# A change to a kernel

A Trainium2 kernel in raw Bass. Each change is traced through the code before it is run; then its result is given, and at the end why.

## The inputs

The reference program's inputs, by name, type and shape:

~~~text
x: float32 [64, 128, 256]
ctx_1024: float32 [64, 128, 256]
L0_attn_in_proj_w: float32 [1288, 256]
L0_attn_conv_w: float32 [768, 1, 4]
L0_attn_conv_b: float32 [768]
L0_attn_norm_w: float32 [512]
L0_attn_out_proj_w: float32 [256, 512]
L0_attn_dt_bias: float32 [8]
L0_attn_A_log: float32 [8]
L0_attn_D_param: float32 [8]
L0_xattn_Wq: float32 [256, 256]
L0_xattn_bq: float32 [256]
L0_xattn_Wk: float32 [256, 256]
L0_xattn_bk: float32 [256]
L0_xattn_Wv: float32 [256, 256]
L0_xattn_bv: float32 [256]
L0_xattn_Wo: float32 [256, 256]
L0_xattn_bo: float32 [256]
L0_ffn_wf: float32 [256, 256]
L0_ffn_uf: float32 [256, 256]
L0_ffn_bf: float32 [256]
L0_ffn_wi: float32 [256, 256]
L0_ffn_ui: float32 [256, 256]
L0_ffn_bi: float32 [256]
L0_ffn_wc: float32 [256, 256]
L0_ffn_uc: float32 [256, 256]
L0_ffn_bc: float32 [256]
L0_ffn_wo: float32 [256, 256]
L0_ffn_uo: float32 [256, 256]
L0_ffn_bo: float32 [256]
L0_ffn_in_c: float32 [256]
L1_attn_w_q: float32 [256, 256]
L1_attn_w_k: float32 [256, 64]
L1_attn_w_v: float32 [256, 64]
L1_attn_w_o: float32 [256, 256]
L1_attn_g: float32 [256]
L1_xattn_Wq: float32 [256, 256]
L1_xattn_bq: float32 [256]
L1_xattn_Wk: float32 [256, 256]
L1_xattn_bk: float32 [256]
L1_xattn_Wv: float32 [256, 256]
L1_xattn_bv: float32 [256]
L1_ffn_gate_w: float32 [8, 256]
L1_ffn_lb_bias: float32 [8]
L1_ffn_expert_gate_w: float32 [8, 128, 256]
L1_ffn_expert_up_w: float32 [8, 128, 256]
L1_ffn_expert_down_w: float32 [8, 256, 128]
L1_ffn_shared_gate_w: float32 [256, 256]
L1_ffn_shared_up_w: float32 [256, 256]
L1_ffn_shared_down_w: float32 [256, 256]
~~~

## The kernel

This version passes the check below. Parts that the changes do not touch are left out, as marked.

~~~python
from contextlib import ExitStack, contextmanager
import numpy as np
import concourse.bass as bass
from concourse import mybir
P = 128
D = 256
DI = 512
NH = 8
HD = 64
CONV = 4
XBC = DI + 2 * P
HEADS = 16
DH = 16
KV = 4
E = 8
# ... lines 16 to 24 left out
ds = bass.ds
# ... lines 26 to 28 left out
PAIRS = E * (E - 1) // 2
# ... lines 30 to 33 left out
def constant_table():
# ... lines 35 to 48 left out
    t[:, C_IOTA:C_IOTA + E] = E - np.arange(E)
# ... lines 50 to 54 left out
    pairs = np.array([(E - 1 - j, E - 1 - i) for j in range(E) for i in range(j)])
# ... lines 56 to 58 left out
SIGNALS = {
# ... lines 60 to 63 left out
    "steps": """
        p_stats p_chain p_xn p_tr p_xnT p_dt p_min p_act p_nd p_cum p_cumT p_kept p_stored
    """.split(),
    "layer0": """
        m_shift m_guess m_n1 m_n2 m_n3 m_n4 m_n5 m_n6 m_n7 m_n8 m_n9 m_n10 m_n11
        c_shift c_guess c_n1 c_n2 c_n3 c_n4 c_n5 c_n6 c_n7 c_n8 c_n9 c_n10 c_n11
        r_shift r_guess r_n1 r_n2 r_n3 r_n4 r_n5 r_n6 r_n7 r_n8 r_n9 r_n10 r_n11
        m_cur m_xn m_tr m_xnT m_xbc m_raw m_tap m_conv2 m_conv m_z m_ztanh m_zg m_xtanh m_xbcs
        m_xtr m_g m_xt m_xdt m_xd m_gm m_cum m_rel m_exp m_M m_y m_yx m_y2 m_ss m_seed m_rs
        m_ytr m_yhi m_ylo m_out m_x1 c_stats c_aggr c_seed c_rs c_xn c_ctx c_x1b c_tr c_hi c_lo c_q
        c_kv c_kb c_qb c_v c_rot c_cos c_qr c_qtr c_kT c_qT c_sc c_max c_exp c_ptr c_pt c_pv
        c_rec c_rinv c_rtr c_rT c_o c_ohi c_olo c_proj c_x2 r_stats r_aggr r_seed r_rs r_xn r_tr r_xnT r_fi
        r_tfi r_go r_tg r_xo r_store r_a r_b r_d
    """.split(),
    "between": """
        w1_load0 w1_load1 w1_load2 w1_load3 w1_load4 w1_load5 w1_load6 w1_load7 w1_scaled w1_tr w1_hi w1_lo b_v b_vrow b_gate l1_small
        l1_wg l1_whi l1_wlo
    """.split(),
    "layer1": """
        s_shift s_guess s_n1 s_n2 s_n3 s_n4 s_n5 s_n6 s_n7 s_n8 s_n9 s_n10 s_n11
# ... lines 84 to 90 stand in the diff
    """.split(),
    "route": """
        w2_load0 w2_load1 w2_load2 w2_load3 w2_load4 w2_load5 w2_load6 w2_load7 w2_scaled w2_tr w2_hi w2_lo
        w3_load0 w3_load1 w3_load2 w3_load3 w3_load4 w3_load5 w3_load6 w3_load7 w3_scaled w3_tr w3_hi w3_lo
        t_table t_chain t_sig t_hot t_tiles t_prefix t_rank t_sums t_tot t_owner t_ownT
    """.split(),
    "experts": """
        f_xn f_tr f_hi f_lo f_gu f_tanh f_tg f_h f_htr f_hhi f_hlo f_acc f_x6
        f_put0 f_put1 f_put2 f_put3 f_put4 f_put5 f_put6 f_put7
        k_row0 k_row1 k_row2 k_row3 k_row4 k_row5 k_row6 k_row7 k_tr k_hi k_lo k_gu k_tanh k_tg k_h k_htr k_hhi
        sp_passed pool_passed k_hlo k_acc k_y k_put0 k_put1 k_put2 k_put3 k_put4 k_put5 k_put6 k_put7
    """.split(),
}
def decoder(nc, args, xo_dram, cum_dram, table, out):
    (x, ctx, in_proj, conv_w, conv_b, norm_w, out_proj, dt_bias, A_log, D_param,
     c_Wq, c_bq, c_Wk, c_bk, c_Wv, c_bv, c_Wo, c_bo,
     wf, uf, bf, wi, ui, bi, wc, uc, bc, wo, uo, bo, in_c,
     s_wq, s_wk, s_wv, s_wo, s_g, d_Wq, d_bq, d_Wk, d_bk, d_Wv, d_bv,
     gate_w, lb_bias, e_gate, e_up, e_down, sh_gate, sh_up, sh_down) = args
    NB = x.shape[0]
    NT = NB * E
    with ExitStack() as stack:
        def sb(name, shape, dt=F32):
            return stack.enter_context(nc.sbuf_tensor(name, shape, dt))
        S = {name: stack.enter_context(nc.semaphore(name))
             for name in ["const_loaded"] + [f"x_loaded{c}" for c in range(8)]}
# ... lines 117 to 124 left out
        bank = [stack.enter_context(nc.psum_tensor(f"bank{k}", [P, 512], F32)) for k in range(8)]
        def past(count):
            return not isinstance(count, int) or count > 0
        def live(b):
            return not isinstance(b, int) or 0 <= b < NB
        def tile(dram, b):
            return dram[b] if isinstance(b, int) else dram[ds(b, 1)].rearrange("o t d -> t (o d)")
# ... lines 132 to 157 left out
        ident = const[:, C_ID:C_ID + P]
# ... lines 159 to 162 left out
        TAB = 3 * NH + 2
        tab = sb("tab", [P, NB * TAB])
        tab3 = tab[:, :].rearrange("p (b n) -> p b n", n=TAB)
# ... lines 166 to 183 left out
        w_gate = sb("w_gate", [P, 2, E])
# ... lines 185 to 202 left out
        lbb = small_cols("lbb", E)
# ... lines 204 to 219 left out
        def weights(pre, scratch, jobs):
# ... lines 221 to 225 left out
            def tensor(e):
                scaled = 0
                for j, (_, n, _, _, sc) in enumerate(jobs):
# ... lines 229 to 233 left out
                    for c in range(n // P):
                        last = e.transpose(bank[j % 4][:, c * P:c * P + P],
                                           stages[j % STAGES][:, c * P:c * P + P], ident)
# ... lines 237 to 291 left out
        def row_statistics(e, pre, b, src, cols, ready, factor=1.0, add=EPS):
# ... lines 293 to 333 left out
        with phase("consts") as block:
# ... lines 335 to 344 left out
            def _(e):
# ... lines 346 to 348 left out
                for c in range(2):
                    last = e.transpose(bank[4][:, c * NH:c * NH + NH], dt_stage[:, c * P:c * P + P],
                                       ident[0:NH, 0:NH])
# ... lines 352 to 410 left out
        with phase("steps") as block:
# ... lines 412 to 418 left out
            def _(e):
# ... lines 420 to 445 left out
                def norm(b, k):
                    if past(b - 3): e.wait_ge(S["p_tr"], b - 3)
                    e.tensor_scalar(pxn[k], x_res[:, ds(b * D, D)], tab[:, ds(b * TAB + 3 * NH, 1)],
                                    tab[:, ds(b * TAB + 3 * NH + 1, 1)], ALU.subtract, ALU.mult)\
# ... lines 450 to 470 left out
            def _(e):
                def transposes(b, k):
                    e.wait_ge(S["p_xn"], b + 1)
                    if past(b - 3): e.wait_ge(S["p_xnT"], b - 3)
                    for c in range(2):
                        last = e.transpose(bank[k][:, c * P:c * P + P], pxn[k][:, c * P:c * P + P], ident)
                    last.then_inc(S["p_tr"], 1)
                def dt_of(b, k):
                    e.wait_ge(S["p_xnT"], b + 1)
                    for c in range(2):
                        last = e.matmul(dt_bank[:, ds(b * NH, NH)], pxT[k][:, c * P:c * P + P], w_dt[:, c, :],
# ... lines 482 to 501 left out
            def _(e):
                def copy(b, k):
                    e.wait_ge(S["p_tr"], b + 1)
                    if past(b - 3): e.wait_ge(S["p_dt"], b - 3)
                    e.activation(pxT[k], bank[k][:, 0:D], ACT.Copy).then_inc(S["p_xnT"], 1)
                for k in range(4):
                    copy(k, k)
                with e.Fori(1, NB // 4) as quarter:
                    for k in range(4):
                        copy(4 * quarter + k, k)
# ... lines 512 to 528 left out
        m_yT = wr(2 * DI).rearrange("p (s k t) -> p s k t", s=2, k=4)
        m_Gm = wk(P)
        cur = tiny[:, 0:TAB]
        c_dec, c_dt = cur[:, NH:2 * NH], cur[:, 2 * NH:3 * NH]
        m_ss_, m_xh_, m_t_, m_r_ = (tiny[:, 26 + k:27 + k] for k in range(4))
        c_cols, r_cols = stat_cols(32), stat_cols(68)
        c_xn_ = wk(D)
        c_ctx_ = wk(D)
        c_T = wr(4 * D).rearrange("p (s k t) -> p s k t", s=2, k=4)
        c_qk = wk(2 * D)
        c_rot_ = wk(2 * D)
        c_qT = wk(2 * D).rearrange("p (o k t) -> p o k t", o=2, k=2)
        c_kT_ = wk(D).rearrange("p (k t) -> p k t", k=2)
        VX = 2 * DH
        c_vx = wk(HEADS * VX)
        c_P = [wk(512), wk(512)]
        c_PT = wk(4 * 512)
        c_rT_ = wk(D)
        c_o_ = layer0_weights.enter_context(nc.sbuf_tensor("c_o_", [P, D], F32))[:, :]
        c_oT = wr(2 * D).rearrange("p (s k t) -> p s k t", s=2, k=2)
        r_xn_ = wk(D)
# ... lines 550 to 556 stand in the diff
                if past(4 * b + 2 * pair): e.wait_ge(S[pre + "_exp"], 4 * b + 2 * pair)
                for blk in range(2):
                    for odd in range(2):
                        c = (2 * blk + odd) * P
                        for g in (2 * pair, 2 * pair + 1):
                            mm = e.matmul(sc_banks[g % 2][:, c:c + P], qT[32 * g:32 * g + 32, odd, blk, :],
                                          kT[32 * g:32 * g + 32, blk, :], start=True, stop=True)
                            if 2 * blk + odd == 3:
                                mm.then_inc(S[pre + "_sc"], 1)
            def maximum(e, b, g):
                e.wait_ge(S[pre + "_sc"], 4 * b + g + 1)
                e.tensor_reduce(a_nm[:, 4 * g:4 * g + 4], sc_banks[g % 2][:, :].rearrange("p (h k) -> p h k", k=P),
                                AX.X, ALU.max, negate=True).then_inc(S[pre + "_max"], 1)
            def exponents(e, b, g):
                e.wait_ge(S[pre + "_max"], 4 * b + g + 1)
                if past(4 * b + g - 1): e.wait_ge(S[pre + "_ptr"], 4 * b + g - 1)
                if g == 0 and past(b): e.wait_ge(S[pre + "_rinv"], b)
                for blk in range(2):
                    for odd in range(2):
                        h, c = head_cols(blk, odd, g), 2 * blk + odd
                        last = e.activation(Pb[g % 2][:, c * P:c * P + P], sc_banks[g % 2][:, c * P:c * P + P], ACT.Exp,
                                            bias=a_nm[:, 4 * g + c:4 * g + c + 1], accum_out=a_sum[:, h:h + 1])
                last.then_inc(S[pre + "_exp"], 1)
            def inverse(e, b):
                e.wait_ge(S[pre + "_exp"], 4 * b + 4)
                if past(b): e.wait_ge(S[pre + "_rtr"], b)
                e.reciprocal(a_ri, a_sum).then_inc(S[pre + "_rec"], 1)
                e.wait_ge(S[pre + "_rec"], b + 1)
                e.tensor_copy(a_wide.rearrange("p (h d) -> p h d", d=DH),
                              a_ri.unsqueeze(2).to_broadcast([P, HEADS, DH])).then_inc(S[pre + "_rinv"], 1)
            def turn(e, b, g):
                e.wait_ge(S[pre + "_exp"], 4 * b + g + 1)
# ... lines 589 to 597 stand in the diff
                if past(b): e.wait_ge(S[pre + "_pv"], b)
                e.activation(PT[:, 512 * g:512 * g + 512], pt_bank[:, :], ACT.Copy).then_inc(S[pre + "_pt"], 1)
# ... lines 600 to 609 stand in the diff
            def take_inverse(e, b):
                e.wait_ge(S[pre + "_rtr"], b + 1)
# ... lines 612 to 618 stand in the diff
                    for odd in range(2):
                        c = (2 * blk + odd) * P
                        for g in range(4):
                            v0 = kv_of(head_cols(blk, odd, g)) * VX - odd * DH
                            last = e.matmul(o_bank[32 * g:32 * g + 32, blk * P:blk * P + P], vx[:, v0:v0 + VX],
                                            PT[:, 512 * g + c:512 * g + c + P], start=odd == 0, stop=odd == 1)
                last.then_inc(S[pre + "_pv"], 1)
            def normalise(e, b, o_):
                e.wait_ge(S[pre + "_pv"], b + 1)
                e.wait_ge(S[pre + "_rT"], b + 1)
                if past(b): e.wait_ge(S[pre + "_ohi"], b)
                e.tensor_tensor(o_, o_bank[:, 0:D], rT, ALU.mult).then_inc(S[pre + "_o"], 1)
            return dict(scores=scores, maximum=maximum, exponents=exponents, inverse=inverse, turn=turn, take=take,
# ... lines 632 to 638 stand in the diff
                def load_sums(b):
                    if past(b): e.wait_ge(S["m_y"], 2 * b)
                    if past(b): e.wait_ge(S["m_ss"], b)
                    src = cum_dram[b] if isinstance(b, int) else cum_dram[ds(b, 1)].rearrange("o n -> (o n)")
                    e.dma_start(m_E.rearrange("p h t -> p (h t)"), src.partition_broadcast(P))\
                        .then_inc(S["m_cum"], 16)
                def load_context(b):
                    if past(b): e.wait_ge(S["c_tr"], b)
                    e.dma_start(c_ctx_, tile(ctx, b)).then_inc(S["c_ctx"], 16)
                def store_output(b):
                    e.wait_ge(S["r_xo"], b + 1)
                    e.dma_start(tile(xo_dram, b), r_xo_[:, :]).then_inc(S["r_store"], 16)
                def step(i):
                    b = i
                    if live(b):
                        load_sums(b)
                    b = i - 4
                    if live(b):
                        store_output(b)
                    b = i
# ... lines 659 to 663 left out
            def _(e):
                def m_transpose(b):
                    e.wait_ge(S["m_xn"], b + 1)
                    if past(b): e.wait_ge(S["m_yx"], b)
                    for c in range(2):
                        last = e.transpose(bank[0][:, c * P:c * P + P], m_xn_[:, c * P:c * P + P], ident)
# ... lines 670 to 682 left out
                def m_tokens(b):
                    e.wait_ge(S["m_xbcs"], b + 1)
                    for j in range(4):
                        last = e.transpose(bank[1][:, j * P:j * P + P], m_acc[:, j, :], ident)
# ... lines 687 to 698 left out
                def m_turn(b):
                    e.wait_ge(S["m_y2"], b + 1)
                    e.wait_ge(S["m_xt"], b + 1)
                    for c in range(4):
                        last = e.transpose(bank[1][:, c * P:c * P + P], m_y_[:, c * P:c * P + P], ident)
# ... lines 704 to 708 left out
                def c_transpose(b):
# ... lines 710 to 712 left out
                    for c in range(4):
                        src = (c_xn_ if c < 2 else c_ctx_)[:, (c % 2) * P:(c % 2) * P + P]
                        last = e.transpose(bank[3][:, c * P:c * P + P], src, ident)
# ... lines 716 to 722 left out
                def c_turn_qk(b):
                    e.wait_ge(S["c_qr"], b + 1)
                    for c in range(4):
                        last = e.transpose(bank[3][:, c * P:c * P + P], c_rot_[:, c * P:c * P + P], ident)
# ... lines 727 to 730 left out
                def r_transpose(b):
# ... lines 732 to 734 left out
                    for c in range(2):
                        last = e.transpose(bank[7][:, c * P:c * P + P], r_xn_[:, c * P:c * P + P], ident)
# ... lines 737 to 969 left out
            def _(e):
# ... lines 971 to 975 left out
                def m_current(b):
                    if past(b): e.wait_ge(S["m_rel"], 2 * b)
                    if past(b): e.wait_ge(S["m_xdt"], b)
                    e.tensor_scalar(cur, tab[:, ds(b * TAB, TAB)], 1.0, None, ALU.mult).then_inc(S["m_cur"], 1)
                    e.wait_ge(S["m_cur"], b + 1)
                    if past(b): e.wait_ge(S["m_tr"], b)
                    apply_norm("m", b, m_xn_, x_res[:, ds(b * D, D)], cur[:, 3 * NH:3 * NH + 1],
# ... lines 983 to 1037 left out
                def m_residual(b):
                    e.wait_ge(S["m_out"], b + 1)
                    e.wait_ge(S["m_rs"], b + 1)
                    e.scalar_tensor_tensor(out=x_res[:, ds(b * D, D)], in0=bank[2][:, 0:D], scalar=m_r_, in1=x_res[:, ds(b * D, D)],
                                           op0=ALU.mult, op1=ALU.add).then_inc(S["m_x1"], 1)
                def c_norm(b):
                    e.wait_ge(S["c_rs"], b + 1)
                    if past(b): e.wait_ge(S["c_tr"], b)
                    apply_norm("c", b, c_xn_, x_res[:, ds(b * D, D)], c_cols[1][:, 0:1], c_cols[5])
# ... lines 1047 to 1058 left out
                def c_residual(b):
                    e.wait_ge(S["c_proj"], b + 1)
                    e.wait_ge(S["c_x1b"], b + 1)
                    e.tensor_tensor(x_res[:, ds(b * D, D)], bank[6][:, D:2 * D], x_res[:, ds(b * D, D)], ALU.add).then_inc(S["c_x2"], 1)
                def r_norm(b):
                    e.wait_ge(S["r_rs"], b + 1)
                    if past(b): e.wait_ge(S["r_tr"], b)
                    apply_norm("r", b, r_xn_, x_res[:, ds(b * D, D)], r_cols[1][:, 0:1], r_cols[5])
# ... lines 1067 to 1078 left out
                def step(i):
# ... lines 1080 to 1092 left out
                    if live(b):
                        row_statistics(e, "c", b, x_res[:, ds(b * D, D)], c_cols, ("m_x1", b + 1))
# ... lines 1095 to 1121 left out
                    if live(b):
                        c_residual(b)
                        row_statistics(e, "r", b, x_res[:, ds(b * D, D)], r_cols, ("c_x2", b + 1))
# ... lines 1125 to 1158 left out
            def _(e):
# ... lines 1160 to 1177 left out
                def add_bias(b):
                    e.wait_ge(S["c_xn"], b + 1)
                    e.tensor_tensor(x_res[:, ds(b * D, D)], x_res[:, ds(b * D, D)], bo2_row, ALU.add).then_inc(S["c_x1b"], 1)
# ... lines 1181 to 1213 left out
        gate_stage = work[0:E, 1280:1280 + D]
# ... lines 1215 to 1221 left out
        with phase("between") as block:
            @block.sync
            def _(e):
                for dst, src in ((qkv_stage[:, :, 0:D], s_wq.rearrange("(k p) n -> p k n", p=P)),
# ... lines 1226 to 1231 left out
                                 (dbv_row, d_bv.partition_broadcast(P)), (lbb, lb_bias.partition_broadcast(P)),
# ... lines 1233 to 1237 left out
            def _(e):
                w1[1](e)
                e.wait_ge(S["l1_small"], 160)
                for c in range(2):
                    last = e.transpose(bank[4][:, c * E:c * E + E], gate_stage[:, c * P:c * P + P], ident[0:E, 0:E])
# ... lines 1243 to 1246 left out
            def _(e):
                w1[2](e)
                e.wait_ge(S["w1_tr"], len(jobs1) + 1)
                e.activation(w_gate[:, :, :], bank[4][:, 0:2 * E].rearrange("p (k n) -> p k n", k=2), ACT.Copy)\
# ... lines 1251 to 1255 left out
            def _(e):
                e.wait_ge(S["l1_small"], 160)
                for k in range(2):
                    e.tensor_tensor(so_stage[:, k, k * P:k * P + P], so_stage[:, k, k * P:k * P + P], ident, ALU.add)
# ... lines 1260 to 1272 left out
        s_T = wr(2 * D).rearrange("p (s k t) -> p s k t", s=2, k=2)
        NR = D + 2 * KV * DH
        s_qr_ = wk(NR)
        s_qT_ = wk(2 * D).rearrange("p (o k t) -> p o k t", o=2, k=2)
        s_kT_ = wk(P)
        s_vx = wk(KV * VX)
        s_P = [wk(512), wk(512)]
        s_PT = wk(4 * 512)
        s_rT_ = wk(D)
        s_o_ = wk(D)
        s_oT = wr(2 * D).rearrange("p (s k t) -> p s k t", s=2, k=2)
        s_cols, d_cols, g_cols = stat_cols(20), stat_cols(32), stat_cols(44)
        d_xn_ = wk(D)
        d_ctx_ = wk(D)
        d_T = wk(2 * D).rearrange("p (k t) -> p k t", k=4)
        d_qkT = wk(4 * P).rearrange("p (k t) -> p k t", k=4)
        d_v_ = wk(D)
        d_P_ = wk(P)
        d_PT = wk(P)
        d_mx, d_nm, d_sum, d_ri = (tiny[:, 56 + k:57 + k] for k in range(4))
        g_xn_ = wk(D)
# ... lines 1294 to 1300 stand in the diff
        with phase("layer1") as block:
            @block.sync
            def _(e):
                def load_output(b):
                    if past(b): e.wait_ge(S["s_u"], b)
                    e.dma_start(s_xo_, tile(xo_dram, b)).then_inc(S["s_xo"], 16)
                def load_context(b):
                    if past(b): e.wait_ge(S["d_tr"], b)
                    e.dma_start(d_ctx_, tile(ctx, b)).then_inc(S["d_ctx"], 16)
                def step(i):
                    b = i
                    if live(b):
                        load_output(b)
                    b = i - 2
                    if live(b):
                        load_context(b)
                pipeline(e, 2, step)
            @block.tensor
            def _(e):
                def s_transpose(b):
                    e.wait_ge(S["s_xn"], b + 1)
                    if past(b): e.wait_ge(S["s_qT"], 2 * b)
                    for c in range(2):
                        last = e.transpose(bank[0][:, c * P:c * P + P], s_xn_[:, c * P:c * P + P], ident)
# ... lines 1325 to 1328 left out
                def s_turn_qk(b):
                    e.wait_ge(S["s_qr"], 2 * b + 2)
                    e.wait_ge(S["s_v"], b + 1)
                    for c in range(3):
                        last = e.transpose(bank[0][:, c * P:c * P + P], s_qr_[:, c * P:c * P + P], ident)
                    last.then_inc(S["s_qtr"], 1)
                def s_out(b):
                    e.wait_ge(S["s_olo"], b + 1)
                    project(e, bank[1][:, D:2 * D], s_oT, w_so, 2, 0, D).then_inc(S["s_proj"], 1)
                def d_transpose(b):
                    e.wait_ge(S["d_xn"], b + 1)
                    e.wait_ge(S["d_ctx"], 16 * (b + 1))
                    if past(b): e.wait_ge(S["d_qk_sb"], b)
                    for c in range(4):
                        src = (d_xn_ if c < 2 else d_ctx_)[:, (c % 2) * P:(c % 2) * P + P]
                        last = e.transpose(bank[5][:, c * P:c * P + P], src, ident)
                    last.then_inc(S["d_tr"], 1)
                def d_project(b):
                    e.wait_ge(S["d_xcT"], b + 1)
                    for c in range(4):
                        last = project32_T(e, bank[5][:, c * P:c * P + P], d_T[:, 2 * (c // 2):2 * (c // 2) + 2, :],
# ... lines 1350 to 1355 stand in the diff
                    e.wait_ge(S["d_v"], b + 1)
                    for k in range(2):
                        last = e.matmul(bank[6][:, 0:P], d_qkT[:, k, :], d_qkT[:, 2 + k, :], start=k == 0, stop=k == 1)
                    last.then_inc(S["d_sc"], 1)
                def d_turn(b):
                    e.wait_ge(S["d_exp"], b + 1)
                    e.transpose(bank[6][:, 0:P], d_P_, ident).then_inc(S["d_ptr"], 1)
                def d_values(b):
                    e.wait_ge(S["d_pt"], b + 1)
                    e.matmul(bank[6][:, 0:D], d_PT, d_v_, start=True, stop=True).then_inc(S["d_pv"], 1)
# ... lines 1366 to 1387 stand in the diff
                        att1["turn_inverse"](e, b)
                    b = i - 4
                    if live(b):
                        d_turn(b)
                    b = i - 1
                    if live(b):
                        s_turn_qk(b)
                    b = i - 3
                    if live(b):
                        d_transpose(b)
                    b = i - 1
                    if live(b):
                        att1["scores"](e, b, 0)
# ... lines 1401 to 1406 stand in the diff
                    b = i - 1
                    if live(b):
                        att1["turn"](e, b, 0)
                        att1["scores"](e, b, 1)
                    b = i
                    if live(b):
                        s_transpose(b)
                    b = i - 1
                    if live(b):
                        att1["turn"](e, b, 1)
                    b = i - 2
                    if live(b):
                        s_out(b)
                    b = i
                    if live(b):
                        s_project(b)
# ... lines 1423 to 1431 stand in the diff
                pipeline(e, 6, step)
            @block.scalar
            def _(e):
                def copy(ready, count, dst, src, done, free=None):
                    if past(count): e.wait_ge(S[ready], count)
                    if free and past(free[1]): e.wait_ge(S[free[0]], free[1])
                    e.activation(dst, src, ACT.Copy).then_inc(S[done], 1)
                def blocks(bk, n):
                    return bank[bk][:, 0:n * P].rearrange("p (k t) -> p k t", k=n)
                def s_tanh(b):
                    e.wait_ge(S["s_u"], b + 1)
                    e.activation(s_h_, s_h_, ACT.Tanh).then_inc(S["s_h"], 1)
                def s_values(b):
                    e.wait_ge(S["s_qr"], 2 * b + 2)
                    if past(b): e.wait_ge(S["s_pv"], b)
                    e.activation(s_vx.rearrange("p (h d) -> p h d", d=VX)[:, :, 0:DH], bank[0][:, D + KV * DH:NQ].rearrange("p (h d) -> p h d", d=DH),
                                 ACT.Copy).then_inc(S["s_v"], 1)
                def s_heads(b):
                    e.wait_ge(S["s_qtr"], b + 1)
                    if past(4 * b): e.wait_ge(S["s_sc"], 4 * b)
                    e.activation(s_kT_, bank[0][:, D:D + P], ACT.Copy).then_inc(S["s_kT"], 1)
                    for odd, mask in enumerate(s_masks):
                        e.activation(s_qT_[:, odd], blocks(0, 2), ACT.Copy, scale=mask).then_inc(S["s_qT"], 1)
# ... lines 1455 to 1460 left out
                    last.then_inc(S["d_qk_sb"], 1)
                def d_exp(b):
                    e.wait_ge(S["d_nmax"], b + 1)
                    if past(b): e.wait_ge(S["d_ptr"], b)
                    if past(b): e.wait_ge(S["d_rinv"], b)
                    e.activation(d_P_, bank[6][:, 0:P], ACT.Exp, scale=1.0 / float(np.sqrt(D)), bias=d_nm,
                                 accum_out=d_sum).then_inc(S["d_exp"], 1)
                def step(i):
                    b = i - 5
                    if live(b):
                        d_exp(b)
                    b = i - 2
                    if live(b):
                        s_values(b)
                    b = i - 3
                    if live(b):
                        att1["take_inverse"](e, b)
                    b = i - 5
                    if live(b):
                        copy("d_ptr", b + 1, d_PT, bank[6][:, 0:P], "d_pt", ("d_pv", b))
# ... lines 1481 to 1489 stand in the diff
                    b = i - 3
                    if live(b):
                        copy("s_o", b + 1, s_oT[:, 0], s_o_.rearrange("p (k t) -> p k t", k=2), "s_ohi", ("s_proj", b))
                    b = i - 2
                    if live(b):
                        att1["exponents"](e, b, 0)
                        att1["exponents"](e, b, 1)
                    b = i - 4
                    if live(b):
                        d_heads(b)
                    b = i - 2
                    if live(b):
                        att1["take"](e, b, 0)
                    b = i - 1
                    if live(b):
                        copy("s_tr", b + 1, s_T[:, 0], blocks(0, 2), "s_hi", ("s_qkv", b))
                    b = i - 2
                    if live(b):
                        att1["exponents"](e, b, 2)
                        att1["exponents"](e, b, 3)
# ... lines 1510 to 1514 left out
                    if live(b):
                        copy("d_vmm", b + 1, d_v_, bank[6][:, 0:D], "d_v", ("d_pv", b))
                pipeline(e, 7, step)
            @block.vector
            def _(e):
# ... lines 1520 to 1530 left out
                def s_join(b):
                    e.wait_ge(S["s_h"], b + 1)
                    e.tensor_tensor(x_res[:, ds(b * D, D)], s_h_, x_res[:, ds(b * D, D)], ALU.add).then_inc(S["s_x3"], 1)
                    stats("s", b, x_res[:, ds(b * D, D)], s_cols, ("s_x3", b + 1), 1.0 + EPS32, EPS * EPS32)
# ... lines 1535 to 1552 left out
                def s_residual(b):
                    e.wait_ge(S["s_proj"], b + 1)
                    e.wait_ge(S["s_xn"], b + 1)
                    e.tensor_tensor(x_res[:, ds(b * D, D)], bank[1][:, D:2 * D], x_res[:, ds(b * D, D)], ALU.add).then_inc(S["s_x4"], 1)
                    stats("d", b, x_res[:, ds(b * D, D)], d_cols, ("s_x4", b + 1))
                def d_maximum(b):
                    e.wait_ge(S["d_sc"], b + 1)
                    if past(b): e.wait_ge(S["d_nmax"], b)
                    e.tensor_reduce(d_mx, bank[6][:, 0:P], AX.X, ALU.max).then_inc(S["d_max"], 1)
                    e.wait_ge(S["d_max"], b + 1)
                    if past(b): e.wait_ge(S["d_exp"], b)
                    e.tensor_scalar(d_nm, d_mx, -1.0 / float(np.sqrt(D)), None, ALU.mult).then_inc(S["d_nmax"], 1)
                def d_residual(b):
                    e.wait_ge(S["d_exp"], b + 1)
                    if past(b): e.wait_ge(S["d_x5"], b)
                    e.reciprocal(d_ri, d_sum).then_inc(S["d_rinv"], 1)
                    e.wait_ge(S["d_pv"], b + 1)
                    e.wait_ge(S["d_x4b"], b + 1)
                    e.wait_ge(S["d_rinv"], b + 1)
                    e.scalar_tensor_tensor(out=x_res[:, ds(b * D, D)], in0=bank[6][:, 0:D], scalar=d_ri,
                                           in1=x_res[:, ds(b * D, D)], op0=ALU.mult, op1=ALU.add).then_inc(S["d_x5"], 1)
                    stats("g", b, x_res[:, ds(b * D, D)], g_cols, ("d_x5", b + 1))
                def g_norm(b):
                    e.wait_ge(S["g_rs"], b + 1)
                    e.tensor_scalar(tab[:, ds(b * TAB + 3 * NH, 1)], g_cols[1][:, 0:1], 1.0, None, ALU.mult)
                    e.tensor_scalar(tab[:, ds(b * TAB + 3 * NH + 1, 1)], g_cols[5], 1.0, None, ALU.mult)
# ... lines 1579 to 1585 stand in the diff
                    if live(b):
                        normed("s", b, s_xn_, x_res[:, ds(b * D, D)], s_cols, "s_tr", b)
                    b = i - 1
                    if live(b):
                        s_head(b)
                    b = i - 3
                    if live(b):
                        att1["maximum"](e, b, 2)
                        att1["maximum"](e, b, 3)
                    b = i - 2
                    if live(b):
                        lo("s_", b, s_T[:, 1], blocks(0, 2), s_T[:, 0])
                    b = i - 3
                    if live(b):
                        att1["take_by_vector"](e, b, 1)
# ... lines 1601 to 1607 stand in the diff
                    if live(b):
                        att1["inverse"](e, b)
                        att1["take_by_vector"](e, b, 3)
                    b = i - 2
                    if live(b):
                        s_rotary(b)
                    b = i - 5
                    if live(b):
                        d_maximum(b)
                    b = i - 1
                    if live(b):
                        s_join(b)
                    b = i - 4
                    if live(b):
                        normed("d", b, d_xn_, x_res[:, ds(b * D, D)], d_cols, "d_tr", b)
                    b = i - 3
                    if live(b):
                        att1["normalise"](e, b, s_o_)
                    b = i - 2
                    if live(b):
                        att1["maximum"](e, b, 0)
                        att1["maximum"](e, b, 1)
                    b = i - 6
                    if live(b):
                        g_norm(b)
                    b = i - 5
                    if live(b):
                        d_residual(b)
                    b = i - 3
                    if live(b):
                        lo("s_o", b, s_oT[:, 1], s_o_.rearrange("p (k t) -> p k t", k=2), s_oT[:, 0])
                pipeline(e, 8, step)
            @block.gpsimd
            def _(e):
                e.memset(blank, 0.0).then_inc(S["blank_ready"], 1)
                e.wait_ge(S["blank_ready"], 1)
                e.iota(blank[:, 0, 2 * D + 2:2 * D + 3].bitcast(I32), [[0, 1]], base=TOKENS, channel_multiplier=1)\
                    .then_inc(S["blank_ready"], 1)
                e.wait_ge(S["blank_ready"], 2)
                for k in range(4):
                    e.dma_start(slots.rearrange("(s k p) d -> k p s d", k=4, p=P)[k],
                                blank.to_broadcast([P, BLANKS // 4, ROW])).then_inc(S["blank"], 16)
                def newton(pre, b, cols):
                    rsqrt_newton(e, pre, b, cols[3], cols[4], cols[5])
                def add_bias(b):
                    e.wait_ge(S["d_xn"], b + 1)
                    e.tensor_tensor(x_res[:, ds(b * D, D)], x_res[:, ds(b * D, D)], dbv_row, ALU.add).then_inc(S["d_x4b"], 1)
                def step(i):
                    b = i - 5
                    if live(b):
                        newton("s", b, s_cols)
# ... lines 1659 to 1670 left out
        for r in range(2):
            jobs2 += [(sh_gate[r * P:(r + 1) * P, :], D, to(w_gu, (16 + 2 * r) * P), 1.0, None),
                      (sh_up[r * P:(r + 1) * P, :], D, to(w_gu, (17 + 2 * r) * P), 1.0, None),
                      (sh_down[r * P:(r + 1) * P, :], D, to(w_dn[:, :, E:E + 2, :], r * P), 1.0, None)]
        jobs3 = []
        for x_ in range(E):
# ... lines 1677 to 1683 left out
        def by_tile(a):
            return a.rearrange("p (b e) -> p b e", e=E)
# ... lines 1686 to 1701 left out
        t_sums, t_mean = wk(2 * E), wk(2 * E)
# ... lines 1703 to 1705 left out
        logits = tab3[:, :, 0:E]
        SPARE = 16 * PAIRS
        with phase("route") as block:
# ... lines 1709 to 1715 left out
            def _(e):
# ... lines 1717 to 1732 left out
                e.matmul(bank[5][:, SPARE:SPARE + 2 * E], const[:, C_ONE:C_ONE + P], t_sums, start=True, stop=True)\
                    .then_inc(S["t_tot"], 1)
                e.wait_ge(S["t_owner"], 1)
                for c in range(2):
                    last = e.transpose(bank[6][0:1, c * P:c * P + SLOTS], t_owner[0:SLOTS, c:c + 1], ident[0:SLOTS, 0:SLOTS])
# ... lines 1738 to 1744 left out
            def _(e):
# ... lines 1746 to 1751 left out
                def wide(a):
                    return a.unsqueeze(2).to_broadcast([P, NB, E])
                def across(a):
                    return a.unsqueeze(1).to_broadcast([P, NB, E])
                def first_of_max(s_, max_, key_, first_):
                    link(e.tensor_reduce(max_, s_, AX.X, ALU.max))
                    link(e.tensor_tensor(t_tmp, s_, wide(max_), ALU.is_equal))
                    link(e.tensor_tensor(t_tmp, t_tmp, across(const[:, C_IOTA:C_IOTA + E]), ALU.mult))
# ... lines 1760 to 1812 left out
                link(e.tensor_reduce(t_sums[:, 0:E], t_s.rearrange("p b e -> p e b"), AX.X, ALU.add))
                e.tensor_reduce(t_sums[:, E:2 * E], t_mask.rearrange("p b e -> p e b"), AX.X, ALU.add).then_inc(S["t_sums"], 1)
                w3[3](e)
                e.wait_ge(S["t_tot"], 1)
                link(e.tensor_scalar(t_mean[:, E:2 * E], bank[5][:, SPARE + E:SPARE + 2 * E], 1.0, None, ALU.max))
                link(e.reciprocal(t_mean[:, E:2 * E], t_mean[:, E:2 * E]))
                link(e.scalar_tensor_tensor(out=t_mean[:, 0:E], in0=bank[5][:, SPARE:SPARE + E], scalar=0.5,
                                            in1=t_mean[:, E:2 * E], op0=ALU.mult, op1=ALU.mult))
                for c, key in enumerate((t_upper, t_lower)):
                    link(e.tensor_tensor(t_tmp, across(const[:, C_IOTA:C_IOTA + E]), wide(key), ALU.is_equal))
                    link(e.tensor_tensor(t_tmp, t_tmp, across(t_mean[:, 0:E]), ALU.mult))
                    link(e.tensor_reduce(where[:, :, c], t_tmp, AX.X, ALU.add))
                e.wait_ge(S["t_ownT"], 1)
                for c in range(2):
                    e.tensor_scalar(owner.rearrange("p (s c) -> p c s", c=2)[:, c], bank[6][0:1, c * P:c * P + SLOTS],
                                    float(D * (E - 2 + c)), None, ALU.add)
# ... lines 1829 to 1839 left out
        def rounds(e, n, ring, lag, step, ahead=None):
            first = -(-(lag + ring) // ring) * ring
            def one(h, k):
                def stage(back, do):
# ... lines 1844 to 1846 left out
                    if not isinstance(h, int) or 0 <= i < n:
# ... lines 1848 to 1858 left out
        def used(count, n):
            return not isinstance(count, int) or count >= n
        RF, RK = 8, 8
        LF, LK = 5, 7
        with phase("experts") as block:
            @block.sync
            def _(e):
                for r in range(RF):
                    e.wait_ge(S[f"f_put{r}"], 16 * (NB // RF))
                def load(i, r, turn):
# ... lines 1869 to 1872 left out
                    src = src[i] if isinstance(i, int) else src[ds(i, 1)].rearrange("o p d -> p (o d)")
# ... lines 1874 to 1878 left out
            def _(e):
                def transpose(i, r, turn):
                    q = r % 2
                    e.wait_ge(S["f_xn"], i + 1)
                    if used(i, 2): e.wait_ge(S["f_lo"], i - 1)
                    for c in range(2):
                        last = e.transpose(bank[6 + q][:, c * P:c * P + P], f_row[:, r, c * P:c * P + P], ident)
                    last.then_inc(S["f_tr"], 1)
# ... lines 1887 to 1891 left out
                def turned(i, r, turn):
# ... lines 1893 to 1895 left out
                    for j in range(2):
                        last = e.transpose(bank[2 + q][:, j * P:j * P + P], f_h_[q][:, j, :], ident)
                    last.then_inc(S["f_htr"], 1)
                def down(i, r, turn):
# ... lines 1900 to 1902 left out
                    for j in range(2):
                        last = mm3(e, bank[4 + q][:, 0:D], (f_hT[q][:, 0, j, :], f_hT[q][:, 1, j, :]),
                                   (w_dn[:, 0, E + j, :], w_dn[:, 1, E + j, :]), j == 0, j == 1)
# ... lines 1906 to 1913 left out
                def k_transpose(i, r, turn):
# ... lines 1915 to 1917 left out
                    for c in range(2):
                        last = e.transpose(bank[6 + q][:, c * P:c * P + P], k_row[:, r, c * P:c * P + P], ident)
                    last.then_inc(S["k_tr"], 1)
                column = {}
                def columns(h, k):
                    first = RK * h + k - 6
                    a, z = (first, first + 6) if not isinstance(h, int) else (max(first, 0), min(first + 6, SLOTS))
                    if isinstance(h, int) and a >= z:
                        return
                    n = 2 * 6 if not isinstance(h, int) else 2 * (z - a)
                    got = nc.values_load_multi_w_load_instructions(
                        owner[0:1, ds(2 * a, n)], engines=[mybir.EngineType.PE], min_val=0, max_val=(E - 1) * D,
                        skip_runtime_bounds_check_because="an expert's number times D")[1]
                    skip = 0 if not isinstance(h, int) else a - first
                    for m, value in enumerate(got):
                        column[(k - 6 + skip + m // 2) % RK, m % 2] = value
                def k_up(i, r, turn):
# ... lines 1935 to 1937 left out
                    for x_ in range(2):
                        of = ds(column[r, x_], 2 * P)
# ... lines 1940 to 1943 left out
                def k_turned(i, r, turn):
# ... lines 1945 to 1947 left out
                    for x_ in range(2):
                        last = e.transpose(bank[2 + q][:, x_ * P:x_ * P + P], f_h_[q][:, x_, :], ident)
                    last.then_inc(S["k_htr"], 1)
                def k_down(i, r, turn):
# ... lines 1952 to 1954 left out
                    for x_ in range(2):
                        of = ds(column[r, x_], D)
# ... lines 1957 to 2014 left out
            def _(e):
                def norm(i, r, turn):
                    if used(i, RF):
                        e.wait_ge(S[f"f_put{r}"], 16 * turn)
                    e.tensor_scalar(f_row[:, r, 0:D], x_res[:, ds(i * D, D)], tab[:, ds(i * TAB + 3 * NH, 1)],
                                    tab[:, ds(i * TAB + 3 * NH + 1, 1)], ALU.subtract, ALU.mult)
                    src = where[:, i] if isinstance(i, int) else where[:, ds(i, 1)].rearrange("p o f -> p (o f)")
# ... lines 2022 to 2042 left out
                def finish(i, r, turn):
                    e.wait_ge(S["f_acc"], i + 1)
                    e.tensor_tensor(f_row[:, r, D:2 * D], bank[4 + r % 2][:, 0:D], x_res[:, ds(i * D, D)], ALU.add)\
# ... lines 2046 to 2132 left out
~~~

## The check

Each version is built for the chip and then run in the instruction-level simulator with its race detector on. The run must end, and the outputs must be finite and agree with the reference within bounds. A version can fail by a data race, a semaphore race, a deadlock, NaN or inf, wrong values, a read of memory that it has not written, or a refusal by the build. The simulator fills memory that was never written with NaN and refuses most reads of bytes that still belong to an earlier tile.

## Change 1, to the kernel above

~~~diff
--- before.py
+++ after.py
@@ -84,7 +84,7 @@
         d_shift d_guess d_n1 d_n2 d_n3 d_n4 d_n5 d_n6 d_n7 d_n8 d_n9 d_n10 d_n11
         g_shift g_guess g_n1 g_n2 g_n3 g_n4 g_n5 g_n6 g_n7 g_n8 g_n9 g_n10 g_n11
         blank_ready blank s_xo s_u s_h s_x3 s_stats s_aggr s_seed s_rs s_xn s_tr s_hi s_lo s_qkv s_qr s_v s_qtr s_kT
-        s_qT s_sc s_max s_exp s_ptr s_pt s_pv s_rec s_rinv s_rtr s_rT s_o s_ohi s_olo s_proj s_x4
+        s_qT s_sc s_max s_exp s_ptr s_pt s_ptv s_pv s_rec s_rinv s_rtr s_rT s_o s_ohi s_olo s_proj s_x4
         d_stats d_aggr d_seed d_rs d_xn d_ctx d_x4b d_tr d_xcT d_qk d_vmm d_qk_sb d_v d_sc d_max
         d_nmax d_exp d_ptr d_pt d_pv d_rinv d_x5 g_stats g_aggr g_seed g_rs g_xn g_tr g_xnT g_lg
         g_sum
@@ -550,7 +550,21 @@
         r_T = wk(D).rearrange("p (k t) -> p k t", k=2)
         def head_cols(blk, odd, g):
             return blk * NH + 2 * g + odd
-        def attention_stage(pre, qT, kT, vx, kv_of, Pb, PT, rT, sc_banks, pt_bank, o_bank, o_free):
+        def attention_stage(pre, qT, kT, vx, kv_of, Pb, PT, rT, sc_banks, pt_banks, o_bank, o_free):
+            two = len(pt_banks) == 2
+            pt_bank = pt_banks[0]
+            def taken(e, b, g):
+                if two:
+                    n = 2 * b + g // 2
+                    if past(n): e.wait_ge(S[pre + ("_ptv" if g % 2 else "_pt")], n)
+                elif past(4 * b + g):
+                    e.wait_ge(S[pre + "_pt"], 4 * b + g)
+            def all_taken(e, b):
+                if two:
+                    e.wait_ge(S[pre + "_pt"], 2 * b + 2)
+                    e.wait_ge(S[pre + "_ptv"], 2 * b + 2)
+                else:
+                    e.wait_ge(S[pre + "_pt"], 4 * b + 4)
             def scores(e, b, pair):
                 e.wait_ge(S[pre + "_kT"], b + 1)
                 e.wait_ge(S[pre + "_qT"], 2 * b + 2)
@@ -589,9 +603,9 @@
                 if g == 0:
                     e.wait_ge(S[pre + "_v"], b + 1)
                     if past(b): e.wait_ge(S[pre + "_rT"], b)
-                if past(4 * b + g): e.wait_ge(S[pre + "_pt"], 4 * b + g)
+                taken(e, b, g)
                 for h in range(4):
-                    last = e.transpose(pt_bank[:, h * P:h * P + P], Pb[g % 2][:, h * P:h * P + P], ident)
+                    last = e.transpose(pt_banks[g % len(pt_banks)][:, h * P:h * P + P], Pb[g % 2][:, h * P:h * P + P], ident)
                 last.then_inc(S[pre + "_ptr"], 1)
             def take(e, b, g):
                 e.wait_ge(S[pre + "_ptr"], 4 * b + g + 1)
@@ -600,10 +614,10 @@
             def take_by_vector(e, b, g):
                 e.wait_ge(S[pre + "_ptr"], 4 * b + g + 1)
                 if past(b): e.wait_ge(S[pre + "_pv"], b)
-                e.tensor_copy(PT[:, 512 * g:512 * g + 512], pt_bank[:, :]).then_inc(S[pre + "_pt"], 1)
+                e.tensor_copy(PT[:, 512 * g:512 * g + 512], pt_banks[-1][:, :]).then_inc(S[pre + "_ptv"], 1)
             def turn_inverse(e, b):
                 e.wait_ge(S[pre + "_rinv"], b + 1)
-                e.wait_ge(S[pre + "_pt"], 4 * b + 4)
+                taken(e, b, 4)
                 for blk in range(2):
                     last = e.transpose(pt_bank[:, blk * P:blk * P + P], a_wide[:, blk * P:blk * P + P], ident)
                 last.then_inc(S[pre + "_rtr"], 1)
@@ -612,7 +626,7 @@
                 if past(b): e.wait_ge(S[pre + "_o"], b)
                 e.activation(rT, pt_bank[:, 0:D], ACT.Copy).then_inc(S[pre + "_rT"], 1)
             def values(e, b):
-                e.wait_ge(S[pre + "_pt"], 4 * b + 4)
+                all_taken(e, b)
                 e.wait_ge(S[pre + "_v"], b + 1)
                 if past(b): e.wait_ge(S[o_free], b)
                 for blk in range(2):
@@ -632,7 +646,7 @@
                         take_by_vector=take_by_vector,
                         turn_inverse=turn_inverse, take_inverse=take_inverse, values=values, normalise=normalise)
         att0 = attention_stage("c", c_qT, c_kT_, c_vx, lambda h: h, c_P, c_PT, c_rT_,
-                               [bank[3], bank[4]], bank[5], bank[6], "c_x2")
+                               [bank[3], bank[4]], [bank[5]], bank[6], "c_x2")
         with phase("layer0") as block:
             @block.sync
             def _(e):
@@ -1294,7 +1308,7 @@
         g_T = wk(D)
         g_mr = tiny[:, 60:62]
         att1 = attention_stage("s", s_qT_, s_kT_.unsqueeze(1).to_broadcast([P, 2, P]), s_vx, lambda h: h % KV,
-                               s_P, s_PT, s_rT_, [bank[2], bank[3]], bank[4], bank[1], "s_x4")
+                               s_P, s_PT, s_rT_, [bank[2], bank[3]], [bank[4], bank[7]], bank[1], "s_x4")
         slots = nc.dram_tensor("pair_rows", (BLANKS * P, ROW), F32, kind="Internal").ap()
         wpos[0] = WORK - ROW
         blank = wk(ROW).unsqueeze(1)
@@ -1350,6 +1364,7 @@
                                            w_dq if c < 2 else w_dk, (c % 2) * P)
                     last.then_inc(S["d_qk"], 1)
                     if past(b): e.wait_ge(S["d_x5"], b)
+                    if past(b - 1): e.wait_ge(S["g_lg"], b - 1)
                     project32(e, bank[6][:, 0:D], d_T[:, 2:4, :], w_dv, 2, 0, D).then_inc(S["d_vmm"], 1)
                 def d_scores(b):
                     e.wait_ge(S["d_qk_sb"], b + 1)
@@ -1366,22 +1381,20 @@
                 def g_transpose(b):
                     e.wait_ge(S["g_xn"], b + 1)
                     if past(b): e.wait_ge(S["g_lg"], b)
+                    e.wait_ge(S["d_x5"], min(b + 2, NB) if isinstance(b, int) else b + 2)
                     for c in range(2):
-                        last = e.transpose(bank[7][:, c * P:c * P + P], g_xn_[:, c * P:c * P + P], ident)
+                        last = e.transpose(bank[6][:, D + c * P:D + c * P + P], g_xn_[:, c * P:c * P + P], ident)
                     last.then_inc(S["g_tr"], 1)
                 def g_logits(b):
                     e.wait_ge(S["g_xnT"], b + 1)
                     for c in range(2):
-                        last = e.matmul(bank[7][:, D:D + E], g_T[:, c * P:c * P + P], w_gate[:, c, :],
+                        last = e.matmul(bank[6][:, D:D + E], g_T[:, c * P:c * P + P], w_gate[:, c, :],
                                         start=c == 0, stop=c == 1)
                     last.then_inc(S["g_sum"], 1)
                 def step(i):
                     b = i - 4
                     if live(b):
                         d_scores(b)
-                    b = i - 6
-                    if live(b):
-                        g_transpose(b)
                     b = i - 2
                     if live(b):
                         att1["values"](e, b)
@@ -1401,6 +1414,10 @@
                     b = i - 4
                     if live(b):
                         d_values(b)
+                    b = i - 5
+                    if live(b):
+                        g_transpose(b)
+                        g_logits(b)
                     b = i - 3
                     if live(b):
                         d_project(b)
@@ -1423,9 +1440,6 @@
                     b = i - 1
                     if live(b):
                         att1["turn"](e, b, 2)
-                    b = i - 6
-                    if live(b):
-                        g_logits(b)
                     b = i - 1
                     if live(b):
                         att1["turn"](e, b, 3)
@@ -1481,9 +1495,9 @@
                     b = i - 2
                     if live(b):
                         s_heads(b)
-                    b = i - 7
-                    if live(b):
-                        copy("g_tr", b + 1, g_T, bank[7][:, 0:D], "g_xnT", ("g_sum", b))
+                    b = i - 6
+                    if live(b):
+                        copy("g_tr", b + 1, g_T, bank[6][:, D:2 * D], "g_xnT", ("g_sum", b))
                     b = i - 4
                     if live(b):
                         copy("d_tr", b + 1, d_T, blocks(5, 4), "d_xcT", ("d_vmm", b))
@@ -1579,7 +1593,7 @@
                     normed("g", b, g_xn_, x_res[:, ds(b * D, D)], g_cols, "g_tr", b)
                 def g_logits(b):
                     e.wait_ge(S["g_sum"], b + 1)
-                    e.tensor_tensor(tab[:, ds(b * TAB, E)], bank[7][:, D:D + E], lbb, ALU.add).then_inc(S["g_lg"], 1)
+                    e.tensor_tensor(tab[:, ds(b * TAB, E)], bank[6][:, D:D + E], lbb, ALU.add).then_inc(S["g_lg"], 1)
                 e.memset(s_vx, 0.0)
                 def step(i):
                     b = i - 2
@@ -1601,7 +1615,7 @@
                     b = i - 4
                     if live(b):
                         s_residual(b)
-                    b = i - 8
+                    b = i - 7
                     if live(b):
                         g_logits(b)
                     b = i - 3
~~~

### Trace

1. The hunks, in order.
- SIGNALS: adds semaphore `s_ptv` to layer1.
- `attention_stage`: takes `pt_banks`; adds `taken` and `all_taken`. `turn` writes `pt_banks[g % len]`, and `take_by_vector` reads `pt_banks[-1]` and increments `_ptv`. `turn_inverse` and `values` get new waits.
- att0 gets `[bank[5]]`; att1 gets `[bank[4], bank[7]]`.
- `d_project`: new wait on `g_lg` at b-1 before its bank 6 write.
- Tensor `g_transpose` and `g_logits`: bank 7 becomes bank 6, columns 256:512, with a new wait on `d_x5`. Both move to i-5, between `d_values` and `d_project`; the old i-6 calls go.
- Scalar `g_tr` copy: i-7 becomes i-6, reading bank 6.
- Vector `g_logits`: reads bank 6, and i-8 becomes i-7.

2. New names. Is `c_ptv` needed? It is not in SIGNALS, and it would be looked up only if layer0 called `take_by_vector`. Layer0's step bodies are left out, so this cannot be settled here. For layer1, `s_ptv` exists before use.

3. Transposes with two banks. g=0 and g=2 write bank 4; g=1 and g=3 write bank 7. Vector takes 1 and 3 (`take_by_vector` calls printed) from `pt_banks[-1]`, bank 7. Scalar takes 0; the call for 2 is left out, but the old total of 4 `s_pt` per b requires it.
- Counts for b=0: `turn(0,2)` has n=1 and waits `s_pt` >= 1; `turn(0,3)` waits `s_ptv` >= 1.
- For b=5: `turn(5,0)` waits `s_pt` >= 10 and `turn(5,1)` waits `s_ptv` >= 10, which is all earlier takes.
- `turn_inverse` calls `taken(e, b, 4)`: n = 2b+2, g even, so `s_pt` >= 2b+2, and both scalar reads of bank 4 are over. `turn(b+1,0)` also waits `s_rT` at b+1, after `take_inverse` has read bank 4.
- `values` waits both counters at 2b+2, so all four quarters of PT are written. Each counter now has one incrementing engine. This part closes.

4. Bank 6, shared between the d chain and the gate. Can a PE write meet a reader? The Trainium skill's PSUM page says two engines on one bank and quadrant collide even at disjoint columns, so ordering must be bank-wide. `g_transpose(b)` waits `d_x5` >= b+2, after `d_residual(b+1)` has read bank 6. `g_logits` waits `g_xnT`, after the scalar read. `d_project(b+2)` then waits `g_lg` >= b+1, after vector has read the logits. The data are ordered, provided every wait can be met.

5. Can `g_transpose(b)` at tensor step b+5 be met? It needs vector's `d_residual(b+1)`, at vector step b+6. Take b=0: tensor step 5, vector step 6. Before that call vector needs:
- `maximum(3,2..3)`: scores from tensor step 4, done.
- `take_by_vector(3,1)` and `(3,3)`: turns from tensor step 4, done.
- `s_residual(2)`: `s_out(2)` at tensor step 4, done.
- `d_maximum(1)`: `d_scores(1)`, start of tensor step 5, done.
- `normalise(3)`: `values(3)` and `turn_inverse(3)`, earlier in tensor step 5.
- `maximum(4,0..1)`: `scores(4,0)`, tensor step 5, before the gate calls.
- `d_residual(1)`: `d_values(1)`, just before `g_transpose(0)`.

Nothing printed there lies behind the wait. `g_norm(0)` precedes `d_residual(1)` in step 6. This wait closes.

6. Can tensor `g_logits(0)` be met? It needs scalar's copy at scalar step 6. Before it, scalar runs `d_exp(1)`, `s_values(4)`, `take_inverse(3)`, the `d_ptr` copy of 1 and `s_heads(4)`. The last needs `s_turn_qk(4)`, tensor step 5, already issued. The copy runs and `g_sum` reaches 1.

7. Can `d_project`'s new wait be met? The line is `if past(b - 1): e.wait_ge(S["g_lg"], b - 1)`.
- Tensor step 3, b=0: b-1 = -1, no wait. Step 4, b=1: 0, no wait.
- Tensor step 5, b=2: waits `g_lg` >= 1, the first increment, from vector's `g_logits(0)`. With `b = i - 7` that is vector step 7.

What does vector do in step 7 before it? The printed order is `normed("s", 5)`, `s_head(6)`, `maximum(e, 4, 2)`, `maximum(e, 4, 3)`, `lo` of 5, `take_by_vector(4, 1)`, `s_residual(3)`, `g_logits(0)`.

`maximum(e, 4, 2)` has `e.wait_ge(S[pre + "_sc"], 4 * b + g + 1)`: `s_sc` >= 19. `scores(4,0)` brings it to 18. Counts 19 and 20 come from `scores(e, 4, 1)`.

8. Where does tensor issue `scores(4,1)`? In its step 5, as `att1["turn"](e, b, 0)` then `att1["scores"](e, b, 1)` with `b = i - 1` = 4. That block stands after `d_project(b)` with `b = i - 3`. Tensor is therefore stopped in `d_project(2)` on `g_lg` >= 1, with `scores(4,1)` behind it. Vector is stopped at `s_sc` >= 19, with `g_logits(0)` behind it. Each waits for the other.

9. Is there another source? `s_sc` is incremented only inside `scores`, and `g_lg` only by vector's `g_logits`. Is b=4 live? `e.Fori(1, NB // 4)` and `RF` = 8 with `16 * (NB // RF)` point to NB of at least 8. `pipeline` is left out, but each engine keeps its calls in printed order within a step, and steps rise. A middle trip has the same shape: `d_project(k)`, tensor step k+3, needs vector step k+5, whose `maximum(k+2, 2)` needs `scores(k+2, 1)` later in tensor step k+3. Further along, `s_out(3)`, needed by `s_residual(3)`, also stands behind `d_project(2)` in tensor step 5, a second edge of the same cycle.

10. Did the old code have this cycle? It waited `d_x5` >= 2 and not `g_lg` in `d_project(2)`; that wait is met by `d_residual(1)` at vector step 6, ahead of `maximum(4,2)`. The new wait reaches one vector step further, past that maximum.

11. Weighing. Split transpose banks and bank 6 data ordering hold on the printed lines; `c_ptv` stays unseen. The cycle between `g_lg` >= 1 on tensor and `s_sc` >= 19 on vector does not depend on timing and falls early in layer1. The forecast is a deadlock.

Verdict before the run: it deadlocks (chance of passing: 4 in 100).

### Result

The version deadlocked.

~~~text
DeadlockException: Deadlock detected!
simulate(): machine quiescent with 28 timeline(s) still parked — deadlock:
  core 0 I-15169: parked on SemWait { wait: SyncWait { sync_type: semaphore, id: 191, ant_name: Some("d_tr"), wait_mode: sem_ge_reg, wait_value: None, wait_reg: Some("SP_tmp_5343") }, receive_overhead_ns: 0 }
  core 0 I-5830: parked on SemWait { wait: SyncWait { sync_type: semaphore, id: 213, ant_name: Some("g_lg"), wait_mode: sem_ge_imm, wait_value: Some(1), wait_reg: None }, receive_overhead_ns: 29 }
  core 0 I-6703: parked on SemWait { wait: SyncWait { sync_type: semaphore, id: 171, ant_name: Some("s_ptr"), wait_mode: sem_ge_imm, wait_value: Some(17), wait_reg: None }, receive_overhead_ns: 4 }
  core 0 I-7500: parked on SemWait { wait: SyncWait { sync_type: semaphore, id: 168, ant_name: Some("s_sc"), wait_mode: sem_ge_imm, wait_value: Some(19), wait_reg: None }, receive_overhead_ns: 7 }
  core 0 I-8591: parked on SemWait { wait: SyncWait { sync_type: semaphore, id: 123, ant_name: Some("d_guess"), wait_mode: sem_ge_reg, wait_value: None, wait_reg: Some("Pool_tmp_8588") }, receive_overhead_ns: 35 }
[cut]
~~~

## Trying a fix

Step 8 found this fault. The message's `g_lg` wait at 1 is tensor's in `d_project(2)`; its `s_sc` wait at 19 is vector's in `maximum(4, 2)`. Vector's `g_logits(b)` must run after `d_residual(b+1)` yet before the next step's maxima, hence at `i - 6`.

~~~diff
--- before.py
+++ after.py
@@ -1616,7 +1616,4 @@
                     if live(b):
                         s_residual(b)
-                    b = i - 7
-                    if live(b):
-                        g_logits(b)
                     b = i - 3
                     if live(b):
@@ -1648,4 +1645,7 @@
                     if live(b):
                         d_residual(b)
+                    b = i - 6
+                    if live(b):
+                        g_logits(b)
                     b = i - 3
                     if live(b):
~~~

Vector's step 6 then raises `d_x5` to 2, waits for `g_sum` and raises `g_lg` to 1 before `maximum(4, 2)`. Scalar's `g_tr` copy needs only `s_heads(4)` and calls before it, all fed by tensor calls ahead of `d_project(2)`. Bank 6 keeps all its waits. The tail keeps the same order, since `g_norm` precedes the call. The risk is a cycle through left-out scalar or Pool calls, or a race the deadlock hid; both look unlikely. Chance of passing: 86 in 100.

The patched version passed the check.

The run confirms that the cycle is gone and no race hid behind it; it was not run on a chip. The patch cures the fault and keeps every hunk but the last, whose place for vector's `g_logits` it moves from `i - 7` to `i - 6`; no hunk was tested alone. Vector now waits for `g_sum` before `lo` of `s_o`. "Fed by tensor calls" is too narrow: `d_exp(1)` waits for `d_nmax` at 2, which vector's `d_maximum(1)` raises, and `s_values(4)` waits for `s_qr` at 10, which vector's `s_rotary(4)` likely raises. Both vector calls stand before `d_residual(1)` in step 6.

## Why change 1 failed

The deciding rule is order within a queue: each queue stops at an unmet semaphore wait, with its later increments behind it. Before the change the gate had bank 7 to itself, so `d_project` waited for `d_x5` and never for `g_lg`. A chip would hang too, since those waits are the program's own; the Trainium skill's page on debugging hangs names an unsatisfiable set of semaphore waits as a cause.

The trace in hindsight. The forecast was right. Steps 7 and 8 decided it and hold. Step 6 is borne out as well: scalar is parked at `s_ptr` >= 17, the wait of `take(4,0)`, which lies after the `g_tr` copy in scalar step 6.

The doubt of step 2 about `c_ptv` is settled: the program was built and the simulation reached layer1. Step 3 rested on the left-out call that takes quarter 2, and step 9 on the left-out `pipeline`. The patched version keeps the two transpose banks and the shared bank 6, so neither is a fault under this check.

To carry over. When a wait on another engine's increment is added, find the pipeline step in which that engine makes the increment. Then check that every wait ahead of it on that queue can be met, through whatever engines, without any work that stands behind the new wait.
